# A change to a kernel

A Trainium2 kernel in raw Bass. Each change is traced through the code before it is run; then its result is given, and at the end why.

## The inputs

From the reference program:

~~~python
kernel_name = 'mk_dlrm_tower_d1_rec_r8_c673d0'
~~~

The reference program's inputs, by name, type and shape:

~~~text
dense_ctx: float32 [1024, 16]
ids: int32 [1024, 32]
tbl_0: float32 [1250, 64]
tbl_1: float32 [125000, 64]
tbl_2: float32 [1000, 64]
tbl_3: float32 [1000, 64]
tbl_4: float32 [1250, 64]
tbl_5: float32 [1000, 64]
tbl_6: float32 [1250, 64]
tbl_7: float32 [1000, 64]
tbl_8: float32 [1250, 64]
tbl_9: float32 [1250, 64]
tbl_10: float32 [1250, 64]
tbl_11: float32 [12500, 64]
tbl_12: float32 [125000, 64]
tbl_13: float32 [1250, 64]
tbl_14: float32 [1250, 64]
tbl_15: float32 [1000, 64]
tbl_16: float32 [12500, 64]
tbl_17: float32 [1250, 64]
tbl_18: float32 [1250, 64]
tbl_19: float32 [125000, 64]
tbl_20: float32 [1000, 64]
tbl_21: float32 [1250, 64]
tbl_22: float32 [1000, 64]
tbl_23: float32 [12500, 64]
tbl_24: float32 [1000, 64]
tbl_25: float32 [1000, 64]
tbl_26: float32 [1250, 64]
tbl_27: float32 [1250, 64]
tbl_28: float32 [12500, 64]
tbl_29: float32 [1000, 64]
tbl_30: float32 [1000, 64]
tbl_31: float32 [12500, 64]
W_top1: float32 [208, 512]
b_top1: float32 [512]
W_top2: float32 [512, 256]
b_top2: float32 [256]
W_top3: float32 [256, 1]
L0_rec_W0: float32 [128, 1024]
L0_rec_b0: float32 [128]
L0_rec_W1: float32 [128, 2048]
L0_rec_b1: float32 [128]
~~~

## The kernel

This version passes the check below.

~~~python
import numpy as np
import concourse.bass as bass
import concourse.mybir as mybir
from contextlib import ExitStack
def cin_tower_program(nc, ids, ident, select, w0_fwd, w0_rev, w0_far, w1, b0, b1, dense, wt1a, wt1b, bt1, wt2, bt2,
                      wt3, tables, y):
    fp32 = mybir.dt.float32
    fp32r = mybir.dt.float32r
    bf16 = mybir.dt.bfloat16
    ALU = mybir.AluOpType
    ACT = mybir.ActivationFunctionType
    AX = mybir.AxisListType
    P = 128
    Q = 32
    F = len(tables)
    D = tables[0].shape[1]
    B = y.shape[0]
    G = B // P
    ND = 4
    N = ND * P
    BPG = D // ND
    T = G * BPG
    NR = F // 4
    RT = NR + 1
    CHUNKS = [(0, 2), (2, 4), (4, 6), (6, 8), (8, 9)]
    NC = len(CHUNKS)
    Z0 = NR // 2
    Z1 = 2 * NR
    ZH = Z1 // 2
    WAY_MADE = [("split", 0), ("whole", 2), ("whole", 4), ("low", 0), ("whole", 6)]
    WAY_TAKEN = [2, 4, 6, 0]
    SPLIT = [k for kind, k in WAY_MADE if kind == "split"]
    NSH = len(SPLIT)
    NSP = 2 * NSH
    NH = ZH // 2 - NSH
    ZT = Z0 // 2 + 2 * NH
    NZ = 4
    NS = 2
    PARTS = 3
    PF = PARTS * F
    SPLITS = 4
    DS = D // SPLITS
    BPS = DS // ND
    HID = 64
    J1 = wt1a.shape[1] // P
    J2 = wt2.shape[2] // P
    GATHERED = 16 * F
    with ExitStack() as ctx:
        def sb(name, shape, dt=fp32):
            return ctx.enter_context(nc.sbuf_tensor(name, shape, dt))
        def sem(name):
            return ctx.enter_context(nc.semaphore(name))
        ids_sb = sb("ids_sb", [P, G * F], mybir.dt.int32)
        ident_sb = sb("ident_sb", [P, P], bf16)
        select_sb = sb("select_sb", [PF, RT, P], bf16)
        w0_sb = sb("w0_sb", [P, Z0, P])
        w0r_sb = sb("w0r_sb", [P, Z0, P])
        w0m_sb = sb("w0m_sb", [3 * Q, P])
        w0m_high = sb("w0m_high", [3 * Q, P], fp32r)
        w0m_stack = sb("w0m_stack", [3 * Q, P], fp32r)
        w1_sb = sb("w1_sb", [P, Z1, P])
        b0_sb = sb("b0_sb", [P, 1])
        b1_sb = sb("b1_sb", [P, 1])
        wt1a_sb = sb("wt1a_sb", [P, J1 * P])
        wt1b_sb = sb("wt1b_sb", [P, J1 * P])
        bt1_sb = sb("bt1_sb", [P, J1])
        wt2_sb = sb("wt2_sb", [P, J1, J2 * P])
        bt2_sb = sb("bt2_sb", [P, J2])
        wt3_sb = sb("wt3_sb", [P, J2])
        emb = sb("emb", [P, F, D])
        rest = sb("rest", [P, DS, F])
        parts = sb("parts", [P, 2, D, PF], bf16)
        stage = sb("stage", [P, 2, ND, PF], bf16)
        turned_x = sb("turned_x", [PF, 2, N], bf16)
        feat = sb("feat", [P, 2, RT, N])
        prod = sb("prod", [P, NZ, 2, N])
        full = sb("full", [P, NS, 2, N])
        high = sb("high", [P, NS, 2, N], fp32r)
        low = sb("low", [P, NS, 2, N], fp32r)
        far = sb("far", [Q, 2, N])
        far_stack = sb("far_stack", [3 * Q, 2, N], fp32r)
        w1_high = sb("w1_high", [P, NSP, 2, P], fp32r)
        w1_low = sb("w1_low", [P, NSP, 2, P], fp32r)
        hid = sb("hid", [P, 2, 2, N])
        rel0 = sb("rel0", [P, 2, N])
        rel1 = sb("rel1", [P, 2, N])
        acc0 = sb("acc0", [P, G * N])
        acc1 = sb("acc1", [P, G * N])
        emb_flat = emb[:, :, :].rearrange("p f d -> p (f d)")
        top_a = emb_flat[:, 0:B]
        top_b = emb_flat[:, B:2 * B]
        feat_flat = feat[:, :, :, :].rearrange("p a r n -> p (a r n)")
        h1 = feat_flat[:, 0:J1 * B].rearrange("p (j b) -> p j b", b=B)
        h2 = feat_flat[:, J1 * B:(J1 + J2) * B].rearrange("p (j b) -> p j b", b=B)
        y_sb = feat_flat[0:1, (J1 + J2) * B:(J1 + J2 + 1) * B]
        turn = [ctx.enter_context(nc.psum_tensor(f"turn{i}", [P, 2 * N], fp32)) for i in range(2)]
        turn_x = ctx.enter_context(nc.psum_tensor("turn_x", [P, N], fp32))
        out0 = ctx.enter_context(nc.psum_tensor("out0", [P, N], fp32))
        out1 = [ctx.enter_context(nc.psum_tensor(f"out1_{i}", [P, N], fp32)) for i in range(2)]
        banks = [turn[0][:, 0:N], turn[0][:, N:2 * N], turn[1][:, 0:N], turn[1][:, N:2 * N],
                 turn_x[:, :], out0[:, :], out1[0][:, :], out1[1][:, :]]
        ids_loaded = sem("ids_loaded")
        gathered = sem("gathered")
        split_step = sem("split_step")
        split = sem("split")
        ident_loaded = sem("ident_loaded")
        w0_loaded = sem("w0_loaded")
        w0_summed = sem("w0_summed")
        w0m_rounded = sem("w0m_rounded")
        w0m_split = sem("w0m_split")
        w1_loaded = sem("w1_loaded")
        bias_loaded = sem("bias_loaded")
        top_loaded = sem("top_loaded")
        acc_cleared = sem("acc_cleared")
        staged = sem("staged")
        x_turned = sem("x_turned")
        x_copied = sem("x_copied")
        selected = sem("selected")
        feat_ready = sem("feat_ready")
        prod_ready = sem("prod_ready")
        prod_used = sem("prod_used")
        full_ready = sem("full_ready")
        high_ready = sem("high_ready")
        low_ready = sem("low_ready")
        split_used = sem("split_used")
        far_ready = sem("far_ready")
        far_rounded = sem("far_rounded")
        far_split = sem("far_split")
        far_used = sem("far_used")
        w1_rounded = sem("w1_rounded")
        w1_split = sem("w1_split")
        hid_ready = sem("hid_ready")
        rel0_ready = sem("rel0_ready")
        rel1_ready = sem("rel1_ready")
        pooled0 = sem("pooled0")
        pooled1 = sem("pooled1")
        folded = sem("folded")
        top_sum = sem("top_sum")
        top_act = sem("top_act")
        stored = sem("stored")
        def wait(eng, semaphore, value):
            if not isinstance(value, int) or value > 0:
                eng.wait_ge(semaphore, value)
        def products_before(t):
            return Z0 // 2 + ZT * t
        def steps(eng, step):
            step(0, 0)
            step(1, 1)
            with eng.Fori(1, T // 2 - 2) as pair:
                step(pair * 2, 0)
                step(pair * 2 + 1, 1)
            for t in range(T - 4, T):
                step(t, t % 2)
        def is_last(t):
            return isinstance(t, int) and t == T - 1
        block = ctx.enter_context(nc.Block())
        @block.sync
        def _(sp):
            sp.dma_start(ids_sb[:, :], ids).then_inc(ids_loaded, 16)
            sp.dma_start(ident_sb[:, :], ident).then_inc(ident_loaded, 16)
            sp.dma_start(select_sb[:, :, :], select).then_inc(ident_loaded, 16)
            sp.dma_start(w0_sb[:, :, :], w0_fwd).then_inc(w0_loaded, 16)
            sp.dma_start(w0r_sb[:, :, :], w0_rev).then_inc(w0_loaded, 16)
            sp.dma_start(w0m_sb[:, :], w0_far).then_inc(w0_loaded, 16)
            sp.dma_start(b0_sb[:, :], b0).then_inc(bias_loaded, 16)
            sp.dma_start(b1_sb[:, :], b1).then_inc(bias_loaded, 16)
            sp.dma_start(w1_sb[:, :, :], w1).then_inc(w1_loaded, 16)
            sp.dma_start(wt1a_sb[:, :], wt1a).then_inc(top_loaded, 16)
            sp.dma_start(wt1b_sb[:, :], wt1b).then_inc(top_loaded, 16)
            sp.dma_start(bt1_sb[:, :], bt1).then_inc(top_loaded, 16)
            sp.dma_start(wt2_sb[:, :, :], wt2).then_inc(top_loaded, 16)
            sp.dma_start(bt2_sb[:, :], bt2).then_inc(top_loaded, 16)
            sp.dma_start(wt3_sb[:, :], wt3).then_inc(top_loaded, 16)
            sp.wait_ge(split, SPLITS * G)
            sp.dma_start(top_a[0:HID, :], dense).then_inc(top_loaded, 16)
            sp.wait_ge(top_act, 2 * J1 + 2 * J2 + 2)
            sp.dma_start(y.rearrange("b a -> a b"), y_sb).then_inc(stored, 16)
            sp.wait_ge(stored, 16)
        @block.gpsimd
        def _(pool):
            def gather(g):
                for f in range(F):
                    nc.gpsimd.indirect_dma_start(
                        emb[:, f, :], None, tables[f],
                        bass.IndirectOffsetOnAxis(ap=ids_sb[:, g * F + f:g * F + f + 1], axis=0))\
                        .then_inc(gathered, 16)
            def split_rows(g):
                pool.wait_ge(gathered, GATHERED * (g + 1))
                if g >= 2:
                    pool.wait_ge(staged, BPG * (g - 1))
                for h in range(SPLITS):
                    n = 3 * (g * SPLITS + h)
                    x = emb[:, :, h * DS:(h + 1) * DS].rearrange("p f d -> p d f")
                    p0, p1, p2 = (parts[:, g % 2, h * DS:(h + 1) * DS, F * i:F * i + F] for i in range(PARTS))
                    nc.gpsimd.tensor_copy(p0, x).then_inc(split_step, 1)
                    pool.wait_ge(split_step, n + 1)
                    if g + h > 0:
                        pool.wait_ge(split, g * SPLITS + h)
                    nc.gpsimd.tensor_tensor(rest[:, :, :], x, p0, op=ALU.subtract).then_inc(split_step, 1)
                    pool.wait_ge(split_step, n + 2)
                    nc.gpsimd.tensor_copy(p1, rest[:, :, :]).then_inc(split_step, 1)
                    pool.wait_ge(split_step, n + 3)
                    nc.gpsimd.tensor_tensor(p2, rest[:, :, :], p1, op=ALU.subtract).then_inc(split, 1)
            pool.wait_ge(ids_loaded, 16)
            for g in range(G):
                if g >= 1:
                    pool.wait_ge(split, SPLITS * g)
                gather(g)
                if g == 0:
                    nc.gpsimd.memset(acc0[:, :], 0.0).then_inc(acc_cleared, 1)
                    nc.gpsimd.memset(acc1[:, :], 0.0).then_inc(acc_cleared, 1)
                split_rows(g)
        @block.scalar
        def _(act):
            def stage_block(t, par):
                wait(act, split, t // BPS + 1)
                wait(act, x_turned, t - 1)
                src = bass.AP(parts, (t & (2 * BPG - 1)) * (ND * PF), [[2 * D * PF, P], [1, ND * PF]])
                nc.scalar.activation(stage[:, par, :, :].rearrange("p d s -> p (d s)"), src, ACT.Copy)\
                    .then_inc(staged, 1)
            def copy_x(t, par):
                wait(act, x_turned, t + 1)
                wait(act, selected, NC * (t - 1))
                nc.scalar.activation(turned_x[:, par, :], turn_x[0:PF, :], ACT.Copy).then_inc(x_copied, 1)
            def copy_chunk(t, par, c):
                lo, hi = CHUNKS[c]
                n = (NC * par + c) % 2
                wait(act, selected, NC * t + c + 1)
                nc.scalar.activation(feat[:, par, lo:hi, :],
                                     turn[n][:, 0:(hi - lo) * N].rearrange("p (r n) -> p r n", n=N),
                                     ACT.Copy).then_inc(feat_ready, 1)
            def round_pair(t, way, i):
                m = NSP * t + NSH * way + i
                at = (NSH * way + i) % NS
                wait(act, full_ready, m + 1)
                wait(act, split_used, m - NS + 1)
                nc.scalar.activation(high[:, at, :, :], full[:, at, :, :], ACT.Copy).then_inc(high_ready, 1)
            def round_far(t, par):
                wait(act, far_ready, t + 1)
                wait(act, far_used, t - 1)
                for q in (0, 2):
                    nc.scalar.activation(far_stack[Q * q:Q * q + Q, par, :], far[:, par, :], ACT.Copy)\
                        .then_inc(far_rounded, 1)
            def relu0(t, par):
                wait(act, far_used, t + 1)
                for q in (0, 2):
                    last = nc.scalar.activation(hid[Q * q:Q * q + HID, par, 0, :], out0[0:HID, :],
                                                ACT.Relu, bias=b0_sb[0:HID, :])
                last.then_inc(hid_ready, 1)
                for q in range(4):
                    h = (q + 1) % 2
                    last = nc.scalar.activation(hid[Q * q:Q * q + Q, par, 1, :], out0[Q * h:Q * h + Q, :],
                                                ACT.Relu, bias=b0_sb[Q * h:Q * h + Q, :])
                last.then_inc(hid_ready, 1)
                wait(act, pooled0, t - 1)
                nc.scalar.activation(rel0[HID:P, par, :], out0[HID:P, :], ACT.Relu,
                                     bias=b0_sb[HID:P, :]).then_inc(rel0_ready, 1)
            def relu1(t, par):
                wait(act, split_used, NSP * (t + 1))
                wait(act, pooled1, t - 1)
                nc.scalar.activation(rel1[:, par, :], out1[par][:, :], ACT.Relu,
                                     bias=b1_sb[:, :]).then_inc(rel1_ready, 1)
            stage_block(0, 0)
            stage_block(1, 1)
            copy_x(0, 0)
            copy_x(1, 1)
            for c in range(NC):
                copy_chunk(0, 0, c)
            stage_block(2, 0)
            act.wait_ge(w0_loaded, 48)
            nc.scalar.activation(w0m_high[:, :], w0m_sb[:, :], ACT.Copy).then_inc(w0m_rounded, 1)
            nc.scalar.activation(w0m_stack[0:2 * Q, :], w0m_sb[0:2 * Q, :], ACT.Copy).then_inc(w0m_rounded, 1)
            round_far(0, 0)
            act.wait_ge(w1_loaded, 16)
            for way in range(2):
                for i, k in enumerate(SPLIT):
                    k += way * ZH
                    nc.scalar.activation(w1_high[:, way * NSH + i, :, :], w1_sb[:, k:k + 2, :], ACT.Copy)\
                        .then_inc(w1_rounded, 1)
            act.wait_ge(bias_loaded, 32)
            relu0(0, 0)
            round_pair(0, 0, 0)
            def step(t, par):
                more = not is_last(t)
                if more:
                    wait(act, prod_ready, products_before(t))
                    copy_chunk(t + 1, 1 - par, 0)
                    copy_chunk(t + 1, 1 - par, 1)
                if more:
                    copy_chunk(t + 1, 1 - par, 2)
                if not (isinstance(t, int) and t == 0):
                    relu1(t - 1, 1 - par)
                if more:
                    copy_chunk(t + 1, 1 - par, 3)
                    round_far(t + 1, 1 - par)
                    copy_chunk(t + 1, 1 - par, 4)
                for i in range(NSH):
                    round_pair(t, 1, i)
                if more:
                    relu0(t + 1, 1 - par)
                if not (isinstance(t, int) and t >= T - 2):
                    copy_x(t + 2, par)
                if more:
                    round_pair(t + 1, 0, 0)
                if not (isinstance(t, int) and t >= T - 3):
                    stage_block(t + 3, 1 - par)
            steps(act, step)
            relu1(T - 1, 1)
            act.wait_ge(top_loaded, 16 * 7)
            for half in range(2):
                for j in range(J1):
                    act.wait_ge(top_sum, half * J1 + j + 1)
                    nc.scalar.activation(h1[:, j, half * N:half * N + N], banks[half * J1 + j], ACT.Relu,
                                         bias=bt1_sb[:, j:j + 1]).then_inc(top_act, 1)
            for half in range(2):
                for j in range(J2):
                    act.wait_ge(top_sum, 2 * J1 + half * J2 + j + 1)
                    nc.scalar.activation(h2[:, j, half * N:half * N + N], banks[half * J2 + j], ACT.Relu,
                                         bias=bt2_sb[:, j:j + 1]).then_inc(top_act, 1)
            for half in range(2):
                act.wait_ge(top_sum, 2 * J1 + 2 * J2 + half + 1)
                nc.scalar.activation(y_sb[:, half * N:half * N + N], banks[4 + half][0:1, :], ACT.Copy)\
                    .then_inc(top_act, 1)
        @block.vector
        def _(dve):
            def next_pair(n, at):
                wait(dve, prod_used, n - NZ + 1)
                return prod[:, at % NZ, :, :]
            def twice(tile):
                return bass.AP(tile.tensor, tile.offset, [tile.ap[0], [0, 2], [1, N]])
            def products0(t, par, n, at):
                features = feat[:, par, 0, :]
                for k in range(0, Z0, 2):
                    wait(dve, feat_ready, NC * t + (k + 2) // 2 + 1)
                    z = next_pair(n + k // 2, at + k // 2)
                    nc.vector.tensor_tensor(z, twice(features), feat[:, par, 1 + k:3 + k, :], op=ALU.mult)\
                        .then_inc(prod_ready, 1)
                wait(dve, feat_ready, NC * t + (1 + Z0) // 2 + 1)
                wait(dve, far_split, t - 1)
                nc.vector.tensor_tensor(far[:, par, :], feat[0:Q, par, 0, :], feat[0:Q, par, 1 + Z0, :],
                                        op=ALU.mult).then_inc(far_ready, 1)
            def split_far(t, par):
                wait(dve, far_rounded, 2 * (t + 1))
                wait(dve, far_used, t - 1)
                nc.vector.tensor_tensor(far_stack[Q:2 * Q, par, :], far[:, par, :],
                                        far_stack[0:Q, par, :].bitcast(fp32), op=ALU.subtract)\
                    .then_inc(far_split, 1)
            def products1(t, par, way, n, at):
                wait(dve, hid_ready, 2 * t + way + 1)
                if way == 0:
                    wait(dve, feat_ready, NC * (t + 1))
                hidden = hid[:, par, way, :]
                for kind, k in WAY_MADE:
                    partners = feat[:, par, 1 + k:3 + k, :]
                    if kind == "whole":
                        z = next_pair(n, at)
                        nc.vector.tensor_tensor(z, twice(hidden), partners, op=ALU.mult).then_inc(prod_ready, 1)
                        n, at = n + 1, at + 1
                        continue
                    i = SPLIT.index(k)
                    m = NSP * t + NSH * way + i
                    slot = (NSH * way + i) % NS
                    if kind == "split":
                        wait(dve, low_ready, m - NS + 1)
                        nc.vector.tensor_tensor(full[:, slot, :, :], twice(hidden), partners, op=ALU.mult)\
                            .then_inc(full_ready, 1)
                    else:
                        wait(dve, high_ready, m + 1)
                        wait(dve, split_used, m - NS + 1)
                        nc.vector.tensor_tensor(low[:, slot, :, :], full[:, slot, :, :],
                                                high[:, slot, :, :].bitcast(fp32), op=ALU.subtract)\
                            .then_inc(low_ready, 1)
            def pool0(t, par):
                wait(dve, rel0_ready, t + 1)
                wait(dve, pooled0, t)
                a = acc0[HID:P, bass.ds((t // BPG) * N, N)]
                nc.vector.tensor_tensor(a, a, rel0[HID:P, par, :], op=ALU.add).then_inc(pooled0, 1)
            def pool1(t, par):
                wait(dve, rel1_ready, t + 1)
                wait(dve, pooled1, t)
                a = acc1[:, bass.ds((t // BPG) * N, N)]
                nc.vector.tensor_tensor(a, a, rel1[:, par, :], op=ALU.add).then_inc(pooled1, 1)
            dve.wait_ge(w0_loaded, 48)
            nc.vector.tensor_tensor(w0_sb[:, :, :], w0_sb[:, :, :], w0r_sb[:, :, :], op=ALU.add)\
                .then_inc(w0_summed, 1)
            products0(0, 0, 0, 0)
            dve.wait_ge(w0m_rounded, 2)
            nc.vector.tensor_tensor(w0m_stack[2 * Q:3 * Q, :], w0m_sb[2 * Q:3 * Q, :],
                                    w0m_high[2 * Q:3 * Q, :].bitcast(fp32), op=ALU.subtract)\
                .then_inc(w0m_split, 1)
            split_far(0, 0)
            for way in range(2):
                for i, k in enumerate(SPLIT):
                    j = way * NSH + i
                    dve.wait_ge(w1_rounded, j + 1)
                    k += way * ZH
                    nc.vector.tensor_tensor(w1_low[:, j, :, :], w1_sb[:, k:k + 2, :],
                                            w1_high[:, j, :, :].bitcast(fp32), op=ALU.subtract)\
                        .then_inc(w1_split, 1)
            dve.wait_ge(acc_cleared, 2)
            def step(t, par):
                n = products_before(t)
                at = products_before(par)
                products1(t, par, 0, n, at)
                pool0(t, par)
                n, at = n + NH, at + NH
                if not is_last(t):
                    products0(t + 1, 1 - par, n, at)
                    n, at = n + Z0 // 2, at + Z0 // 2
                if not (isinstance(t, int) and t == 0):
                    pool1(t - 1, 1 - par)
                if not is_last(t):
                    split_far(t + 1, 1 - par)
                products1(t, par, 1, n, at)
            steps(dve, step)
            pool1(T - 1, 1)
            dve.wait_ge(top_loaded, 16 * 7)
            dve.wait_ge(pooled0, T)
            dve.wait_ge(pooled1, T)
            HG = G // 2
            for half in range(2):
                cols = slice(half * HG * N, (half + 1) * HG * N)
                for acc, top, lo in ((acc0, top_a, HID), (acc1, top_b, 0)):
                    nc.vector.tensor_reduce(
                        top[lo:P, half * N:half * N + N].rearrange("p (g b) -> p g b", b=P),
                        acc[lo:P, cols].rearrange("p (g d b) -> p g b d", d=ND, b=P),
                        axis=AX.X, op=ALU.add).then_inc(folded, 1)
        @block.tensor
        def _(pe):
            def turn_parts(t, par):
                wait(pe, staged, t + 1)
                wait(pe, x_copied, t)
                for d in range(ND):
                    last = nc.tensor.matmul(turn_x[0:PF, d * P:d * P + P], stage[:, par, d, :], ident_sb[:, :],
                                            start=True, stop=True)
                last.then_inc(x_turned, 1)
            def select_chunk(t, par, c):
                lo, hi = CHUNKS[c]
                n = (NC * par + c) % 2
                if c == 0:
                    wait(pe, x_copied, t + 1)
                wait(pe, feat_ready, NC * t + c - 1)
                for r in range(lo, hi):
                    last = nc.tensor.matmul(turn[n][:, (r - lo) * N:(r - lo) * N + N], select_sb[:, r, :],
                                            turned_x[:, par, :], start=True, stop=True)
                last.then_inc(selected, 1)
            def layer0(t, par, n, at):
                wait(pe, rel0_ready, t)
                for k in range(Z0):
                    wait(pe, prod_ready, n + k // 2 + 1)
                    last = nc.tensor.matmul(out0[:, :], w0_sb[:, k, :], prod[:, (at + k // 2) % NZ, k % 2, :],
                                            start=(k == 0), stop=False)
                    if k % 2:
                        last.then_inc(prod_used, 1)
                wait(pe, far_rounded, 2 * (t + 1))
                wait(pe, far_split, t + 1)
                nc.tensor.matmul(out0[:, :], w0m_stack[:, :], far_stack[:, par, :], start=False, stop=True)\
                    .then_inc(far_used, 1)
            def layer1(t, par, way, n, at):
                if way == 0:
                    wait(pe, rel1_ready, t - 1)
                for turn_no, k in enumerate(WAY_TAKEN):
                    for half in range(2):
                        c = 2 * turn_no + half
                        if way == 0 and c < NC and not is_last(t):
                            select_chunk(t + 1, 1 - par, c)
                        start = way == 0 and c == 0
                        stop = way == 1 and c == ZH - 1
                        if k not in SPLIT:
                            wait(pe, prod_ready, n + 1)
                            last = nc.tensor.matmul(out1[par][:, :], w1_sb[:, way * ZH + k + half, :],
                                                    prod[:, at % NZ, half, :], start=start, stop=stop)
                            if half:
                                last.then_inc(prod_used, 1)
                                n, at = n + 1, at + 1
                            continue
                        j = NSH * way + SPLIT.index(k)
                        m, slot = NSP * t + j, j % NS
                        wait(pe, high_ready, m + 1)
                        nc.tensor.matmul(out1[par][:, :], w1_high[:, j, half, :], high[:, slot, half, :],
                                         start=start, stop=False)
                        nc.tensor.matmul(out1[par][:, :], w1_low[:, j, half, :], high[:, slot, half, :],
                                         start=False, stop=False)
                        wait(pe, low_ready, m + 1)
                        last = nc.tensor.matmul(out1[par][:, :], w1_high[:, j, half, :], low[:, slot, half, :],
                                                start=False, stop=stop)
                        if half:
                            last.then_inc(split_used, 1)
            pe.wait_ge(ident_loaded, 32)
            turn_parts(0, 0)
            turn_parts(1, 1)
            for c in range(NC):
                select_chunk(0, 0, c)
            pe.wait_ge(w0_summed, 1)
            pe.wait_ge(w0m_split, 1)
            layer0(0, 0, 0, 0)
            pe.wait_ge(w1_loaded, 16)
            pe.wait_ge(w1_split, NSP)
            def step(t, par):
                n = products_before(t)
                at = products_before(par)
                layer1(t, par, 0, n, at)
                n, at = n + NH, at + NH
                if not is_last(t):
                    layer0(t + 1, 1 - par, n, at)
                    n, at = n + Z0 // 2, at + Z0 // 2
                if not (isinstance(t, int) and t >= T - 2):
                    turn_parts(t + 2, par)
                layer1(t, par, 1, n, at)
            steps(pe, step)
            pe.wait_ge(top_loaded, 16 * 7)
            pe.wait_ge(rel1_ready, T)
            for half in range(2):
                cols = slice(half * N, half * N + N)
                pe.wait_ge(folded, 2 * half + 2)
                for j in range(J1):
                    bank = banks[half * J1 + j]
                    nc.tensor.matmul(bank, wt1a_sb[:, j * P:j * P + P], top_a[:, cols], start=True, stop=False)
                    nc.tensor.matmul(bank, wt1b_sb[:, j * P:j * P + P], top_b[:, cols], start=False, stop=True)\
                        .then_inc(top_sum, 1)
            for half in range(2):
                cols = slice(half * N, half * N + N)
                pe.wait_ge(top_act, (half + 1) * J1)
                for j in range(J2):
                    for i in range(J1):
                        last = nc.tensor.matmul(banks[half * J2 + j], wt2_sb[:, i, j * P:j * P + P], h1[:, i, cols],
                                                start=(i == 0), stop=(i == J1 - 1))
                    last.then_inc(top_sum, 1)
            for half in range(2):
                cols = slice(half * N, half * N + N)
                pe.wait_ge(top_act, 2 * J1 + (half + 1) * J2)
                for i in range(J2):
                    last = nc.tensor.matmul(banks[4 + half][0:1, :], wt3_sb[:, i:i + 1], h2[:, i, cols],
                                            start=(i == 0), stop=(i == J2 - 1))
                last.then_inc(top_sum, 1)
def kernel(**inputs):
    import concourse.bacc as _bacc
    from ml_dtypes import bfloat16 as bf16
    from concourse.bass_utils import run_bass_kernel_spmd as _run
    P, F = 128, 32
    x = {k: np.asarray(v) for k, v in inputs.items()}
    B = x["ids"].shape[0]
    G = B // P
    f = np.arange(F)
    def partner(k, q):
        return (f + 4 * k + q) % F
    select = np.zeros((3, F, 9, P), bf16)
    for q in range(4):
        select[:, f, 0, F * q + f] = 1
        for k in range(8):
            select[:, partner(k, q), 1 + k, F * q + f] = 1
    select = select.reshape(3 * F, 9, P)
    w0 = x["L0_rec_W0"].reshape(P, F, F)
    fwd = np.zeros((P, 4, P), np.float32)
    rev = np.zeros((P, 4, P), np.float32)
    far = np.concatenate([w0[:, f, partner(4, 0)].T] * 3)
    w1s = x["L0_rec_W1"].reshape(P, 2, F, F)
    w1 = np.zeros((P, 16, P), np.float32)
    for q in range(4):
        rows = slice(F * q, F * q + F)
        for k in range(8):
            if k < 4:
                fwd[rows, k, :] = w0[:, f, partner(k, q)].T
            if k < 4 and k + q > 0:
                rev[rows, k, :] = w0[:, partner(k, q), f].T
            for way in range(2):
                w1[rows, way * 8 + k, :] = w1s[:, (q + way) % 2, f, partner(k, q)].T
    wt1 = x["W_top1"]
    nd = x["dense_ctx"].shape[1]
    wt1a = np.zeros((P, wt1.shape[1]), np.float32)
    wt1a[0:nd] = wt1[192:192 + nd]
    wt1a[64:128] = wt1[0:64]
    dense = np.zeros((64, B), np.float32)
    dense[0:nd] = x["dense_ctx"].T
    arrays = {
        "ids": x["ids"].reshape(G, P, F).transpose(1, 0, 2).reshape(P, G * F),
        "ident": np.eye(P, dtype=bf16), "select": select,
        "w0_fwd": fwd, "w0_rev": rev, "w0_far": far, "w1": w1,
        "b0": x["L0_rec_b0"].reshape(P, 1), "b1": x["L0_rec_b1"].reshape(P, 1),
        "dense": dense, "wt1a": wt1a, "wt1b": wt1[64:192],
        "bt1": x["b_top1"].reshape(4, P).T,
        "wt2": x["W_top2"].reshape(4, P, 256).transpose(1, 0, 2),
        "bt2": x["b_top2"].reshape(2, P).T,
        "wt3": x["W_top3"].reshape(2, P).T,
    }
    names = list(arrays)
    for i in range(F):
        arrays[f"tbl_{i}"] = x[f"tbl_{i}"]
    nc = _bacc.Bacc("TRN2", target_bir_lowering=False, num_devices=1)
    aps, feed = {}, {}
    for name, a in arrays.items():
        a = np.ascontiguousarray(a)
        feed[f"in_{name}_dram"] = a
        aps[name] = nc.dram_tensor(f"in_{name}_dram", a.shape, mybir.dt.from_np(a.dtype), kind="ExternalInput").ap()
    y = nc.dram_tensor("out_0_dram", (B, 1), mybir.dt.float32, kind="ExternalOutput").ap()
    cin_tower_program(nc, *[aps[n] for n in names], [aps[f"tbl_{i}"] for i in range(F)], y)
    r = _run(nc, [feed], core_ids=[0])
    return r.results[0]["out_0_dram"]
~~~

## The check

Each version is built for the chip and then run in the instruction-level simulator with its race detector on. The run must end, and the outputs must be finite and agree with the reference within bounds. A version can fail by a data race, a semaphore race, a deadlock, NaN or inf, wrong values, a read of memory that it has not written, or a refusal by the build. The simulator fills memory that was never written with NaN and refuses most reads of bytes that still belong to an earlier tile.

## Change 1, to the kernel above

~~~diff
--- before.py
+++ after.py
@@ -2,11 +2,10 @@
 import concourse.bass as bass
 import concourse.mybir as mybir
 from contextlib import ExitStack
-def cin_tower_program(nc, ids, ident, select, w0_fwd, w0_rev, w0_far, w1, b0, b1, dense, wt1a, wt1b, bt1, wt2, bt2,
+def cin_tower_program(nc, ids, ident, w0_fwd, w0_rev, w0_far, w1, b0, b1, dense, wt1a, wt1b, bt1, wt2, bt2,
                       wt3, tables, y):
     fp32 = mybir.dt.float32
     fp32r = mybir.dt.float32r
-    bf16 = mybir.dt.bfloat16
     ALU = mybir.AluOpType
     ACT = mybir.ActivationFunctionType
     AX = mybir.AxisListType
@@ -22,8 +21,7 @@
     T = G * BPG
     NR = F // 4
     RT = NR + 1
-    CHUNKS = [(0, 2), (2, 4), (4, 6), (6, 8), (8, 9)]
-    NC = len(CHUNKS)
+    LOADS = [(0, 3), (3, 7), (7, RT)]
     Z0 = NR // 2
     Z1 = 2 * NR
     ZH = Z1 // 2
@@ -36,14 +34,10 @@
     ZT = Z0 // 2 + 2 * NH
     NZ = 4
     NS = 2
-    PARTS = 3
-    PF = PARTS * F
-    SPLITS = 4
-    DS = D // SPLITS
-    BPS = DS // ND
     HID = 64
     J1 = wt1a.shape[1] // P
     J2 = wt2.shape[2] // P
+    FEAT_LOADED = 16 * 4
     GATHERED = 16 * F
     with ExitStack() as ctx:
         def sb(name, shape, dt=fp32):
@@ -51,8 +45,7 @@
         def sem(name):
             return ctx.enter_context(nc.semaphore(name))
         ids_sb = sb("ids_sb", [P, G * F], mybir.dt.int32)
-        ident_sb = sb("ident_sb", [P, P], bf16)
-        select_sb = sb("select_sb", [PF, RT, P], bf16)
+        ident_sb = sb("ident_sb", [P, P])
         w0_sb = sb("w0_sb", [P, Z0, P])
         w0r_sb = sb("w0r_sb", [P, Z0, P])
         w0m_sb = sb("w0m_sb", [3 * Q, P])
@@ -67,11 +60,9 @@
         wt2_sb = sb("wt2_sb", [P, J1, J2 * P])
         bt2_sb = sb("bt2_sb", [P, J2])
         wt3_sb = sb("wt3_sb", [P, J2])
-        emb = sb("emb", [P, F, D])
-        rest = sb("rest", [P, DS, F])
-        parts = sb("parts", [P, 2, D, PF], bf16)
-        stage = sb("stage", [P, 2, ND, PF], bf16)
-        turned_x = sb("turned_x", [PF, 2, N], bf16)
+        emb = sb("emb", [P, F, 2, D])
+        stage = sb("stage", [P, 2, F, ND])
+        turned_x = sb("turned_x", [P, 2, P])
         feat = sb("feat", [P, 2, RT, N])
         prod = sb("prod", [P, NZ, 2, N])
         full = sb("full", [P, NS, 2, N])
@@ -86,23 +77,21 @@
         rel1 = sb("rel1", [P, 2, N])
         acc0 = sb("acc0", [P, G * N])
         acc1 = sb("acc1", [P, G * N])
-        emb_flat = emb[:, :, :].rearrange("p f d -> p (f d)")
+        emb_flat = emb[:, :, :, :].rearrange("p f a d -> p (f a d)")
         top_a = emb_flat[:, 0:B]
         top_b = emb_flat[:, B:2 * B]
         feat_flat = feat[:, :, :, :].rearrange("p a r n -> p (a r n)")
         h1 = feat_flat[:, 0:J1 * B].rearrange("p (j b) -> p j b", b=B)
         h2 = feat_flat[:, J1 * B:(J1 + J2) * B].rearrange("p (j b) -> p j b", b=B)
         y_sb = feat_flat[0:1, (J1 + J2) * B:(J1 + J2 + 1) * B]
-        turn = [ctx.enter_context(nc.psum_tensor(f"turn{i}", [P, 2 * N], fp32)) for i in range(2)]
         turn_x = ctx.enter_context(nc.psum_tensor("turn_x", [P, N], fp32))
-        out0 = ctx.enter_context(nc.psum_tensor("out0", [P, N], fp32))
+        out0 = [ctx.enter_context(nc.psum_tensor(f"out0_{i}", [P, N], fp32)) for i in range(2)]
         out1 = [ctx.enter_context(nc.psum_tensor(f"out1_{i}", [P, N], fp32)) for i in range(2)]
-        banks = [turn[0][:, 0:N], turn[0][:, N:2 * N], turn[1][:, 0:N], turn[1][:, N:2 * N],
-                 turn_x[:, :], out0[:, :], out1[0][:, :], out1[1][:, :]]
+        spare = [ctx.enter_context(nc.psum_tensor(f"tower_{i}", [P, N], fp32)) for i in range(3)]
+        banks = [x[:, :] for x in spare + [turn_x] + out0 + out1]
+        scratch = nc.dram_tensor("features_by_row", (2 * 2 * F * N,), fp32)
         ids_loaded = sem("ids_loaded")
         gathered = sem("gathered")
-        split_step = sem("split_step")
-        split = sem("split")
         ident_loaded = sem("ident_loaded")
         w0_loaded = sem("w0_loaded")
         w0_summed = sem("w0_summed")
@@ -115,8 +104,8 @@
         staged = sem("staged")
         x_turned = sem("x_turned")
         x_copied = sem("x_copied")
-        selected = sem("selected")
-        feat_ready = sem("feat_ready")
+        x_stored = sem("x_stored")
+        feat_loaded = [[sem(f"feat_loaded_{i}_{par}") for par in range(2)] for i in range(len(LOADS))]
         prod_ready = sem("prod_ready")
         prod_used = sem("prod_used")
         full_ready = sem("full_ready")
@@ -143,6 +132,9 @@
                 eng.wait_ge(semaphore, value)
         def products_before(t):
             return Z0 // 2 + ZT * t
+        def wait_features(dve, part, t, par):
+            each = FEAT_LOADED * (2 if part == 0 else 1)
+            wait(dve, feat_loaded[part][par], each // 2 * (t + 2 - par))
         def steps(eng, step):
             step(0, 0)
             step(1, 1)
@@ -158,7 +150,6 @@
         def _(sp):
             sp.dma_start(ids_sb[:, :], ids).then_inc(ids_loaded, 16)
             sp.dma_start(ident_sb[:, :], ident).then_inc(ident_loaded, 16)
-            sp.dma_start(select_sb[:, :, :], select).then_inc(ident_loaded, 16)
             sp.dma_start(w0_sb[:, :, :], w0_fwd).then_inc(w0_loaded, 16)
             sp.dma_start(w0r_sb[:, :, :], w0_rev).then_inc(w0_loaded, 16)
             sp.dma_start(w0m_sb[:, :], w0_far).then_inc(w0_loaded, 16)
@@ -171,64 +162,73 @@
             sp.dma_start(wt2_sb[:, :, :], wt2).then_inc(top_loaded, 16)
             sp.dma_start(bt2_sb[:, :], bt2).then_inc(top_loaded, 16)
             sp.dma_start(wt3_sb[:, :], wt3).then_inc(top_loaded, 16)
-            sp.wait_ge(split, SPLITS * G)
+            def store_x(t, par, made=0):
+                wait(sp, x_copied, t + 1)
+                for copy in range(2):
+                    if copy:
+                        wait(sp, full_ready, made)
+                    dst = bass.AP(scratch, (2 * par + copy) * F * N, [[P, P], [1, P]])
+                    sp.dma_start(dst, turned_x[:, par, :]).then_inc(x_stored, 16)
+            def load_features(t, par, part):
+                lo, hi = LOADS[part]
+                for q in range(4):
+                    rows = slice(Q * q, Q * q + Q)
+                    if lo == 0:
+                        sp.dma_start(feat[rows, par, 0, :], bass.AP(scratch, 2 * par * F * N, [[N, Q], [1, N]]))\
+                            .then_inc(feat_loaded[part][par], 16)
+                    first = max(lo, 1)
+                    src = bass.AP(scratch, (2 * par * F + 4 * (first - 1) + q) * N,
+                                  [[N, Q], [4 * N, hi - first], [1, N]])
+                    sp.dma_start(feat[rows, par, first:hi, :], src).then_inc(feat_loaded[part][par], 16)
+            store_x(0, 0)
+            store_x(1, 1)
+            sp.wait_ge(x_stored, 64)
+            for part in range(len(LOADS)):
+                load_features(0, 0, part)
+            def step(t, par):
+                if not is_last(t):
+                    wait(sp, x_stored, 32 * (t + 2))
+                    if isinstance(t, int) and t == T - 2:
+                        sp.wait_ge(full_ready, NSP * t)
+                    load_features(t + 1, 1 - par, 0)
+                    wait(sp, prod_ready, products_before(t) - 1)
+                    load_features(t + 1, 1 - par, 1)
+                    wait(sp, prod_ready, products_before(t))
+                    load_features(t + 1, 1 - par, 2)
+                if not (isinstance(t, int) and t >= T - 2):
+                    store_x(t + 2, par, NSP * (t + 1))
+            steps(sp, step)
+            sp.wait_ge(staged, T)
             sp.dma_start(top_a[0:HID, :], dense).then_inc(top_loaded, 16)
             sp.wait_ge(top_act, 2 * J1 + 2 * J2 + 2)
             sp.dma_start(y.rearrange("b a -> a b"), y_sb).then_inc(stored, 16)
             sp.wait_ge(stored, 16)
         @block.gpsimd
         def _(pool):
-            def gather(g):
+            pool.wait_ge(ids_loaded, 16)
+            for g in range(G):
+                if g >= 2:
+                    pool.wait_ge(staged, BPG * (g - 1))
                 for f in range(F):
                     nc.gpsimd.indirect_dma_start(
-                        emb[:, f, :], None, tables[f],
+                        emb[:, f, g % 2, :], None, tables[f],
                         bass.IndirectOffsetOnAxis(ap=ids_sb[:, g * F + f:g * F + f + 1], axis=0))\
                         .then_inc(gathered, 16)
-            def split_rows(g):
-                pool.wait_ge(gathered, GATHERED * (g + 1))
-                if g >= 2:
-                    pool.wait_ge(staged, BPG * (g - 1))
-                for h in range(SPLITS):
-                    n = 3 * (g * SPLITS + h)
-                    x = emb[:, :, h * DS:(h + 1) * DS].rearrange("p f d -> p d f")
-                    p0, p1, p2 = (parts[:, g % 2, h * DS:(h + 1) * DS, F * i:F * i + F] for i in range(PARTS))
-                    nc.gpsimd.tensor_copy(p0, x).then_inc(split_step, 1)
-                    pool.wait_ge(split_step, n + 1)
-                    if g + h > 0:
-                        pool.wait_ge(split, g * SPLITS + h)
-                    nc.gpsimd.tensor_tensor(rest[:, :, :], x, p0, op=ALU.subtract).then_inc(split_step, 1)
-                    pool.wait_ge(split_step, n + 2)
-                    nc.gpsimd.tensor_copy(p1, rest[:, :, :]).then_inc(split_step, 1)
-                    pool.wait_ge(split_step, n + 3)
-                    nc.gpsimd.tensor_tensor(p2, rest[:, :, :], p1, op=ALU.subtract).then_inc(split, 1)
-            pool.wait_ge(ids_loaded, 16)
-            for g in range(G):
-                if g >= 1:
-                    pool.wait_ge(split, SPLITS * g)
-                gather(g)
                 if g == 0:
                     nc.gpsimd.memset(acc0[:, :], 0.0).then_inc(acc_cleared, 1)
                     nc.gpsimd.memset(acc1[:, :], 0.0).then_inc(acc_cleared, 1)
-                split_rows(g)
+                pool.wait_ge(gathered, GATHERED * (g + 1))
         @block.scalar
         def _(act):
             def stage_block(t, par):
-                wait(act, split, t // BPS + 1)
+                wait(act, gathered, GATHERED * (t // BPG + 1))
                 wait(act, x_turned, t - 1)
-                src = bass.AP(parts, (t & (2 * BPG - 1)) * (ND * PF), [[2 * D * PF, P], [1, ND * PF]])
-                nc.scalar.activation(stage[:, par, :, :].rearrange("p d s -> p (d s)"), src, ACT.Copy)\
-                    .then_inc(staged, 1)
+                src = bass.AP(emb, (t & (2 * BPG - 1)) * ND, [[F * 2 * D, P], [2 * D, F], [1, ND]])
+                nc.scalar.activation(stage[:, par, :, :], src, ACT.Copy).then_inc(staged, 1)
             def copy_x(t, par):
                 wait(act, x_turned, t + 1)
-                wait(act, selected, NC * (t - 1))
-                nc.scalar.activation(turned_x[:, par, :], turn_x[0:PF, :], ACT.Copy).then_inc(x_copied, 1)
-            def copy_chunk(t, par, c):
-                lo, hi = CHUNKS[c]
-                n = (NC * par + c) % 2
-                wait(act, selected, NC * t + c + 1)
-                nc.scalar.activation(feat[:, par, lo:hi, :],
-                                     turn[n][:, 0:(hi - lo) * N].rearrange("p (r n) -> p r n", n=N),
-                                     ACT.Copy).then_inc(feat_ready, 1)
+                wait(act, x_stored, 32 * (t - 1))
+                nc.scalar.activation(turned_x[:, par, :], turn_x[:, 0:P], ACT.Copy).then_inc(x_copied, 1)
             def round_pair(t, way, i):
                 m = NSP * t + NSH * way + i
                 at = (NSH * way + i) % NS
@@ -242,18 +242,19 @@
                     nc.scalar.activation(far_stack[Q * q:Q * q + Q, par, :], far[:, par, :], ACT.Copy)\
                         .then_inc(far_rounded, 1)
             def relu0(t, par):
+                wait(act, prod_ready, products_before(t - 1))
                 wait(act, far_used, t + 1)
                 for q in (0, 2):
-                    last = nc.scalar.activation(hid[Q * q:Q * q + HID, par, 0, :], out0[0:HID, :],
+                    last = nc.scalar.activation(hid[Q * q:Q * q + HID, par, 0, :], out0[par][0:HID, :],
                                                 ACT.Relu, bias=b0_sb[0:HID, :])
                 last.then_inc(hid_ready, 1)
                 for q in range(4):
                     h = (q + 1) % 2
-                    last = nc.scalar.activation(hid[Q * q:Q * q + Q, par, 1, :], out0[Q * h:Q * h + Q, :],
+                    last = nc.scalar.activation(hid[Q * q:Q * q + Q, par, 1, :], out0[par][Q * h:Q * h + Q, :],
                                                 ACT.Relu, bias=b0_sb[Q * h:Q * h + Q, :])
                 last.then_inc(hid_ready, 1)
                 wait(act, pooled0, t - 1)
-                nc.scalar.activation(rel0[HID:P, par, :], out0[HID:P, :], ACT.Relu,
+                nc.scalar.activation(rel0[HID:P, par, :], out0[par][HID:P, :], ACT.Relu,
                                      bias=b0_sb[HID:P, :]).then_inc(rel0_ready, 1)
             def relu1(t, par):
                 wait(act, split_used, NSP * (t + 1))
@@ -264,8 +265,6 @@
             stage_block(1, 1)
             copy_x(0, 0)
             copy_x(1, 1)
-            for c in range(NC):
-                copy_chunk(0, 0, c)
             stage_block(2, 0)
             act.wait_ge(w0_loaded, 48)
             nc.scalar.activation(w0m_high[:, :], w0m_sb[:, :], ACT.Copy).then_inc(w0m_rounded, 1)
@@ -282,18 +281,10 @@
             round_pair(0, 0, 0)
             def step(t, par):
                 more = not is_last(t)
-                if more:
-                    wait(act, prod_ready, products_before(t))
-                    copy_chunk(t + 1, 1 - par, 0)
-                    copy_chunk(t + 1, 1 - par, 1)
-                if more:
-                    copy_chunk(t + 1, 1 - par, 2)
                 if not (isinstance(t, int) and t == 0):
                     relu1(t - 1, 1 - par)
                 if more:
-                    copy_chunk(t + 1, 1 - par, 3)
                     round_far(t + 1, 1 - par)
-                    copy_chunk(t + 1, 1 - par, 4)
                 for i in range(NSH):
                     round_pair(t, 1, i)
                 if more:
@@ -330,12 +321,13 @@
                 return bass.AP(tile.tensor, tile.offset, [tile.ap[0], [0, 2], [1, N]])
             def products0(t, par, n, at):
                 features = feat[:, par, 0, :]
+                wait_features(dve, 0, t, par)
                 for k in range(0, Z0, 2):
-                    wait(dve, feat_ready, NC * t + (k + 2) // 2 + 1)
+                    if k == 2:
+                        wait_features(dve, 1, t, par)
                     z = next_pair(n + k // 2, at + k // 2)
                     nc.vector.tensor_tensor(z, twice(features), feat[:, par, 1 + k:3 + k, :], op=ALU.mult)\
                         .then_inc(prod_ready, 1)
-                wait(dve, feat_ready, NC * t + (1 + Z0) // 2 + 1)
                 wait(dve, far_split, t - 1)
                 nc.vector.tensor_tensor(far[:, par, :], feat[0:Q, par, 0, :], feat[0:Q, par, 1 + Z0, :],
                                         op=ALU.mult).then_inc(far_ready, 1)
@@ -348,7 +340,7 @@
             def products1(t, par, way, n, at):
                 wait(dve, hid_ready, 2 * t + way + 1)
                 if way == 0:
-                    wait(dve, feat_ready, NC * (t + 1))
+                    wait_features(dve, 2, t, par)
                 hidden = hid[:, par, way, :]
                 for kind, k in WAY_MADE:
                     partners = feat[:, par, 1 + k:3 + k, :]
@@ -427,34 +419,22 @@
                         axis=AX.X, op=ALU.add).then_inc(folded, 1)
         @block.tensor
         def _(pe):
-            def turn_parts(t, par):
+            def turn_features(t, par):
                 wait(pe, staged, t + 1)
                 wait(pe, x_copied, t)
-                for d in range(ND):
-                    last = nc.tensor.matmul(turn_x[0:PF, d * P:d * P + P], stage[:, par, d, :], ident_sb[:, :],
-                                            start=True, stop=True)
-                last.then_inc(x_turned, 1)
-            def select_chunk(t, par, c):
-                lo, hi = CHUNKS[c]
-                n = (NC * par + c) % 2
-                if c == 0:
-                    wait(pe, x_copied, t + 1)
-                wait(pe, feat_ready, NC * t + c - 1)
-                for r in range(lo, hi):
-                    last = nc.tensor.matmul(turn[n][:, (r - lo) * N:(r - lo) * N + N], select_sb[:, r, :],
-                                            turned_x[:, par, :], start=True, stop=True)
-                last.then_inc(selected, 1)
+                nc.tensor.matmul(turn_x[:, 0:P], stage[:, par, :, :].rearrange("p f d -> p (f d)"), ident_sb[:, :],
+                                 start=True, stop=True, is_transpose=True).then_inc(x_turned, 1)
             def layer0(t, par, n, at):
-                wait(pe, rel0_ready, t)
+                wait(pe, rel0_ready, t - 1)
                 for k in range(Z0):
                     wait(pe, prod_ready, n + k // 2 + 1)
-                    last = nc.tensor.matmul(out0[:, :], w0_sb[:, k, :], prod[:, (at + k // 2) % NZ, k % 2, :],
+                    last = nc.tensor.matmul(out0[par][:, :], w0_sb[:, k, :], prod[:, (at + k // 2) % NZ, k % 2, :],
                                             start=(k == 0), stop=False)
                     if k % 2:
                         last.then_inc(prod_used, 1)
                 wait(pe, far_rounded, 2 * (t + 1))
                 wait(pe, far_split, t + 1)
-                nc.tensor.matmul(out0[:, :], w0m_stack[:, :], far_stack[:, par, :], start=False, stop=True)\
+                nc.tensor.matmul(out0[par][:, :], w0m_stack[:, :], far_stack[:, par, :], start=False, stop=True)\
                     .then_inc(far_used, 1)
             def layer1(t, par, way, n, at):
                 if way == 0:
@@ -462,8 +442,6 @@
                 for turn_no, k in enumerate(WAY_TAKEN):
                     for half in range(2):
                         c = 2 * turn_no + half
-                        if way == 0 and c < NC and not is_last(t):
-                            select_chunk(t + 1, 1 - par, c)
                         start = way == 0 and c == 0
                         stop = way == 1 and c == ZH - 1
                         if k not in SPLIT:
@@ -486,11 +464,9 @@
                                                 start=False, stop=stop)
                         if half:
                             last.then_inc(split_used, 1)
-            pe.wait_ge(ident_loaded, 32)
-            turn_parts(0, 0)
-            turn_parts(1, 1)
-            for c in range(NC):
-                select_chunk(0, 0, c)
+            pe.wait_ge(ident_loaded, 16)
+            turn_features(0, 0)
+            turn_features(1, 1)
             pe.wait_ge(w0_summed, 1)
             pe.wait_ge(w0m_split, 1)
             layer0(0, 0, 0, 0)
@@ -505,7 +481,7 @@
                     layer0(t + 1, 1 - par, n, at)
                     n, at = n + Z0 // 2, at + Z0 // 2
                 if not (isinstance(t, int) and t >= T - 2):
-                    turn_parts(t + 2, par)
+                    turn_features(t + 2, par)
                 layer1(t, par, 1, n, at)
             steps(pe, step)
             pe.wait_ge(top_loaded, 16 * 7)
@@ -535,7 +511,6 @@
                 last.then_inc(top_sum, 1)
 def kernel(**inputs):
     import concourse.bacc as _bacc
-    from ml_dtypes import bfloat16 as bf16
     from concourse.bass_utils import run_bass_kernel_spmd as _run
     P, F = 128, 32
     x = {k: np.asarray(v) for k, v in inputs.items()}
@@ -544,12 +519,6 @@
     f = np.arange(F)
     def partner(k, q):
         return (f + 4 * k + q) % F
-    select = np.zeros((3, F, 9, P), bf16)
-    for q in range(4):
-        select[:, f, 0, F * q + f] = 1
-        for k in range(8):
-            select[:, partner(k, q), 1 + k, F * q + f] = 1
-    select = select.reshape(3 * F, 9, P)
     w0 = x["L0_rec_W0"].reshape(P, F, F)
     fwd = np.zeros((P, 4, P), np.float32)
     rev = np.zeros((P, 4, P), np.float32)
@@ -574,7 +543,7 @@
     dense[0:nd] = x["dense_ctx"].T
     arrays = {
         "ids": x["ids"].reshape(G, P, F).transpose(1, 0, 2).reshape(P, G * F),
-        "ident": np.eye(P, dtype=bf16), "select": select,
+        "ident": np.eye(P, dtype=np.float32),
         "w0_fwd": fwd, "w0_rev": rev, "w0_far": far, "w1": w1,
         "b0": x["L0_rec_b0"].reshape(P, 1), "b1": x["L0_rec_b1"].reshape(P, 1),
         "dense": dense, "wt1a": wt1a, "wt1b": wt1[64:192],
~~~

### Trace

1. The hunks, in order.
- Signature and constants: `select`, bf16, `CHUNKS`, `PARTS` and `SPLITS` go. `LOADS = [(0, 3), (3, 7), (7, RT)]` and `FEAT_LOADED = 64` come.
- SBUF: `ident_sb` is fp32, `emb` is [P,F,2,D], `stage` [P,2,F,ND], `turned_x` [P,2,P]; `parts`, `rest` and `select_sb` go.
- PSUM: `turn_x`, two `out0`, two `out1`, three `spare`. DRAM: `scratch`.
- Semaphores: `split_step`, `split`, `selected` and `feat_ready` go; `x_stored` and six `feat_loaded` come.
- SP: `store_x`, `load_features`, and a wait on `staged`.
- Pool: gathers into halves of `emb`.
- ACT: `stage_block`, `copy_x`, a new wait in `relu0`; `copy_chunk` goes.
- DVE: `wait_features`.
- PE: `turn_features`, `out0[par]`, `rel0_ready` at t-1.
- Host: fp32 identity.

2. Space and shapes. The top code uses two halves of N=512, so B=1024 and G=8; before the change, with `emb` [P,F,D], `top_b` needs F*D ≥ 2048, so D ≥ 64. With D=64, BPG=16 and T=128. `parts` took 24576 B and `emb` grows by 8192 B, so SBUF shrinks. PSUM has 8 one-bank tensors, which fills the 8 banks exactly. `banks` lists 3+1+2+2=8.

3. Transpose legality. `stage` and `ident_sb` are fp32, and `turn_x[:, 0:P]` is fp32 [128,128] in one bank. The Trainium skill's PSUM page says transposes write the input dtype uncast, so fp32 into fp32 fits. Stationary data against an identity gives `in.T`, so partition f*4+d holds batch b in its columns.

4. Are the scratch indices right? The store writes row f*4+d at (f*4+d)*128+b = f*512+d*128+b, which is feature f's row of N. Each copy is 128*128=16384=F*N. A load reads feature p+4*(r-1)+q; the maximum is 31+28+3=62, below 64, so wrap-around falls in copy 1. This equals `partner(k, q)` with k=r-1. Row 0 uses no q. The indices hold.

5. Gather and stage. Source offset `(t & 31) * 4` with strides 2D and 1 gives half g%2 and block t%16. `emb[:, f, g % 2, :]` is overwritten at g≥2 after `staged` reaches 16*(g-1), covering every group up to g-2. Pool waits for all of `gathered` before the next group, so no later increment meets ACT's wait on GATHERED*(g+1).

6. Feature counts. Part 0 has 8 DMAs, 128 per load; parts 1 and 2 have 64. `each // 2 * (t + 2 - par)` gives each for t=0 and t=1, 2*each for t=2, and 64*each for t=127. Products k=0 need rows 1,2 (part 0); k=2 rows 3,4 and far row 5 (part 1); `products1` rows 7,8 (part 2). All are waited for.

7. Can a load overwrite rows still read? Z0=4, NH=3, ZT=8, so `products_before(t)`=2+8t. SP step t loads t+1 over block t-1.
- Part 1 waits for 8t+1, all but the last product of way 1 of t-1. That last is k=6, rows 7,8, so rows 3..6 are free.
- Part 2 waits for 8t+2, when k=6 is done.
- Part 0 has rows 1,2 read by the split product of way 1, `full_ready` 2t. The previous `store_x(t + 1, ..., NSP * t)` already waited for that count on SP. Step T-2 repeats it.
- The same points lie after DVE's waits on block t-1, so increments of t+1 cannot fill those earlier waits.

8. Is scratch overwritten early? `store_x(t+2)` copy 0 waits only for `x_copied` t+3. Part 2 of block t reads features 24..31 from copy 0, and the SP wait on 2+8t does not show part 2 landed. But `copy_x(t+2)` sits in ACT step t after `round_pair(t, 1, 0)`, which waits `full_ready` 2t+2; DVE makes that after `wait_features(dve, 2, t, par)`. So `x_copied` t+3 implies that all loads of t landed. The chain closes it.

9. Could two stores in flight satisfy one wait? SP issues stores 0 and 1, then waits 64; step t waits 32*(t+2), everything issued so far. ACT's `copy_x(2)` waits only 32, which increments of either store could meet. It follows `relu0(1)`, which needs `far_used` 2, hence features 1, hence loads issued after SP saw 64. All 64 happened before that wait. In general `copy_x(t)` follows features t-1, hence 32t. The Trainium skill's DMA page warns against a shared semaphore with two DMAs in flight; here full totals precede each use.

10. ACT after removal of the chunk copies. The dropped `prod_ready` wait protected `hid`; the new `wait(act, prod_ready, products_before(t - 1))` in `relu0` restores it: for argument t+1 it waits 2+8t, past both ways of t-1. For argument 0 it is -6 and skipped. `round_far(t+1)` keeps its `far_used` wait.

11. PSUM reuse. `out0[par]` at t was last read by `relu0(t-2)`, whose final increment is `rel0_ready` t-1; ACT is strict FIFO. `turn_x` rewrites wait on `x_copied` t. The top layers start after `folded` and `rel1_ready` T, past all readers of `out0`, `out1` and `turn_x`.

12. Deadlock, step 0: SP loads 1 once 64 stores and `prod_ready` 2 hold, both from the prologue. DVE makes way 0, then products of 1; ACT runs `round_far(1)`, `round_pair(0,1)`, `relu0(1)`, `copy_x(2)`; PE turned 2 after `layer0(1)`, with `staged` 3 from the prologue. SP stores 2 and waits `full_ready` 2, made by DVE once `hid_ready` 2 is there. Middle steps repeat this shifted. At T-2 no store follows; T-1 does nothing on SP.

13. The tail. `top_a` and `top_b` lie in `emb`; dense waits `staged` T, and DVE waits `top_loaded` 112, which counts 7 DMAs including dense. `h1` lies over `feat`, 7168 of 9216 columns; all loads were waited on by DVE before `folded`.

14. Forecast: no fault was met. The riskiest access is the copy 0 store over scratch still read by part 2, closed by `wait(act, full_ready, m + 1)` ahead of `copy_x`. What remains is how the builder takes the internal DRAM tensor and the transpose flag. The version is expected to pass.

Verdict before the run: it passes the check (chance of passing: 83 in 100).

### Result

The version passed the check.

## Why change 1 passed

A near version failed with a semaphore race:

~~~text
SemaphoreRace: SP (I-90) increments semaphore 115:feat_loaded_0 from 128 to 144 and is not ordered after DVE (I-1418)'s wait for it >= 128, which can be met by SP (I-73) (incremented it to 16), SP (I-74) (incremented it to 32), SP (I-75) (incremented it to 48), SP (I-76) (incremented it to 64), SP (I-77) (incremented it to 80), SP (I-78) (incremented it to 96), SP (I-79) (incremented it to 112), SP (I-80) (incremented it to 128) and also by SP (I-74) (incremented it to 32), SP (I-75) (incremented it to 48), SP (I-76) (incremented it to 64), SP (I-77) (incremented it to 80), SP (I-78) (incremented it to 96), SP (I-79) (incremented it to 112), SP (I-80) (incremented it to 128) and this update: [cut]
~~~

From that version to this one:

~~~diff
--- before.py
+++ after.py
@@ -106,5 +106,5 @@
         x_copied = sem("x_copied")
         x_stored = sem("x_stored")
-        feat_loaded = [sem(f"feat_loaded_{i}") for i in range(len(LOADS))]
+        feat_loaded = [[sem(f"feat_loaded_{i}_{par}") for par in range(2)] for i in range(len(LOADS))]
         prod_ready = sem("prod_ready")
         prod_used = sem("prod_used")
@@ -133,4 +133,7 @@
         def products_before(t):
             return Z0 // 2 + ZT * t
+        def wait_features(dve, part, t, par):
+            each = FEAT_LOADED * (2 if part == 0 else 1)
+            wait(dve, feat_loaded[part][par], each // 2 * (t + 2 - par))
         def steps(eng, step):
             step(0, 0)
@@ -173,9 +176,9 @@
                     if lo == 0:
                         sp.dma_start(feat[rows, par, 0, :], bass.AP(scratch, 2 * par * F * N, [[N, Q], [1, N]]))\
-                            .then_inc(feat_loaded[part], 16)
+                            .then_inc(feat_loaded[part][par], 16)
                     first = max(lo, 1)
                     src = bass.AP(scratch, (2 * par * F + 4 * (first - 1) + q) * N,
                                   [[N, Q], [4 * N, hi - first], [1, N]])
-                    sp.dma_start(feat[rows, par, first:hi, :], src).then_inc(feat_loaded[part], 16)
+                    sp.dma_start(feat[rows, par, first:hi, :], src).then_inc(feat_loaded[part][par], 16)
             store_x(0, 0)
             store_x(1, 1)
@@ -319,8 +322,8 @@
             def products0(t, par, n, at):
                 features = feat[:, par, 0, :]
-                wait(dve, feat_loaded[0], 2 * FEAT_LOADED * (t + 1))
+                wait_features(dve, 0, t, par)
                 for k in range(0, Z0, 2):
                     if k == 2:
-                        wait(dve, feat_loaded[1], FEAT_LOADED * (t + 1))
+                        wait_features(dve, 1, t, par)
                     z = next_pair(n + k // 2, at + k // 2)
                     nc.vector.tensor_tensor(z, twice(features), feat[:, par, 1 + k:3 + k, :], op=ALU.mult)\
@@ -338,5 +341,5 @@
                 wait(dve, hid_ready, 2 * t + way + 1)
                 if way == 0:
-                    wait(dve, feat_loaded[2], FEAT_LOADED * (t + 1))
+                    wait_features(dve, 2, t, par)
                 hidden = hid[:, par, way, :]
                 for kind, k in WAY_MADE:
~~~

The place most easily broken is the completion count of the feature loads. SP step 0 issues block 1's part 0 after only `wait(sp, x_stored, 32 * (t + 2))`, already met at 64, so block 0's loads may still be in flight.

In the near version both blocks incremented `feat_loaded[part]`, and DVE waited for `2 * FEAT_LOADED * (t + 1)`, 128 at t=0. The message shows that 128 can be met by I-73 to I-80, or without I-73's 16 and with I-90's. I-73 to I-80 are likely block 0's eight part 0 loads, and I-90 likely block 1's first.

The rule is in the message, and the Trainium skill's DMA page gives the same warning about DMAs in flight on one semaphore. Here `feat_loaded[part][par]` separates adjacent blocks. The next user of one semaphore is block t+2. Its loads come after `wait(sp, full_ready, made)` in `store_x(t + 2, par, NSP * (t + 1))`. DVE reaches that count only in way 1 of block t, after its three feature waits for t. So each wait of `each // 2 * (t + 2 - par)` asks for everything issued so far on that semaphore.

The trace in hindsight. The forecast was right. Step 7 decided it: SP's loads of t+1 come after DVE's waits on t-1, the other user of that semaphore. Step 6 gave the counts by parity, but no step said that blocks t and t+1 need separate semaphores, where the near version failed.

Step 12 is false in "64 stores": `x_stored` is 64 after four DMAs. Step 13 is false in "`h1` lies over `feat`, 7168 of 9216 columns": `h1` takes 4096; `h1`, `h2` and `y_sb` together take 7168.

Step 2 guessed D=64; the bound it gives is only at least 64. The pass settles step 14's doubt about the DRAM tensor and the transpose flag in build and simulator; a chip run is not run.

To carry over. When double-buffered DMA loads signal by semaphore, check whether the next buffer's increments are ordered neither after the consumer's wait on the current ones nor after the increments that wait counts; if so, see that each buffer has its own semaphore and that its reuse follows the earlier wait or the increments it counted.
